# A change to a kernel

A Trainium2 kernel in raw Bass. Each change is traced through the code before it is run; then its result is given, and at the end why.

## The inputs

From the reference program:

~~~python
kernel_name = 'mk_conv_attn_hybrid_d2_conv_nhwc1024_r4_ac42e3'
~~~

The reference program's inputs, by name, type and shape:

~~~text
x: float32 [16, 16, 16, 256]
L0_conv_t: float32 [16]
L0_conv_weights1: float32 [16, 16, 16, 2]
L0_conv_ke_weights: float32 [4, 8, 32]
L0_conv_ke_bias: float32 [1, 1, 32]
L1_attn_W_q: float32 [256, 256]
L1_attn_W_k: float32 [256, 256]
L1_attn_W_v: float32 [256, 256]
L1_attn_W_o: float32 [256, 256]
L1_ffn_router_w: float32 [256, 8]
L1_ffn_w_fc: float32 [8, 256, 1024]
L1_ffn_w_proj: float32 [8, 1024, 256]
~~~

## The kernel

This version passes the check below. Parts that the changes do not touch are left out, as marked.

~~~python
from contextlib import ExitStack
import numpy as np
import concourse.bass as bass
from concourse import mybir
F32 = mybir.dt.float32
BF16 = mybir.dt.bfloat16
F32R = mybir.dt.float32r
I32 = mybir.dt.int32
ALU = mybir.AluOpType
ACT = mybir.ActivationFunctionType
AX_X = mybir.AxisListType.X
P = 128
B, HT, WI, D = 16, 16, 16, 256
TOK = B * HT * WI
SEQ = HT * WI
NT = TOK // P
DH = D // P
MODES = 16
MC = 2 * MODES
NG = WI * MC // P
HEADS, MIDCH = 4, 32
CHUNKS = 4
CB = B // CHUNKS
CT = CB * DH
GN_EPS, LN_EPS = 1e-5, 1e-5
E, DFF = 8, 1024
# ... lines 27 to 30 left out
PT = NT // PAIRS
WHERE = 64
# ... lines 33 to 44 left out
PI_LOW = 3.1415925
def two_pi_parts():
    parts, rest = [], TWO_PI
    for _ in range(3):
        step = 2.0 ** (np.floor(np.log2(rest)) - 8)
        parts.append(float(np.floor(rest / step) * step))
# ... lines 51 to 57 stand in the diff
    return [a[:, int(end - n):int(end)] for end, n in zip(ends, parts)]
def constants():
    l = np.arange(D)
    x = np.arange(MODES)
    angle = 2 * np.pi * np.outer(l, x) / D
    dft = np.stack([np.cos(angle), -np.sin(angle)], axis=-1).reshape(D, MC)
    weight = np.where(x == 0, 1.0, 2.0)[:, None] / D
    idft = np.stack([np.cos(angle.T) * weight, -np.sin(angle.T) * weight], axis=1).reshape(MC, D)
    same_mode = np.repeat(np.repeat(np.eye(MODES), 2, 0), 2, 1)
    c, c2 = np.arange(MC)[:, None] % 2, np.arange(MC)[None, :] % 2
    sign_r = np.where((c == 1) & (c2 == 0), -1.0, 1.0)
    sign_i = np.where((c == 0) & (c2 == 1), 1.0, -1.0)
    masks = np.stack([same_mode * sign_r, same_mode * sign_i, same_mode * (c == 0)], axis=1)
    masks = np.tile(masks, (4, 1, 1))
    q, k = np.arange(P)[:, None], np.arange(P)[None, :]
    causal = np.where(k <= q, 0.0, MASKED)
    half = MIDCH // 2
    steps = -np.float32(np.log(10000.0)) * np.arange(half, dtype=np.float32) / np.float32(half)
    freqs = np.exp(steps.astype(np.float64)).astype(np.float32)
    angles = np.stack([np.tile(freqs, 2), np.repeat([1.0, 0.0], half), np.repeat([0.0, 1.0], half)], axis=1)
    f = np.float32
    fill = np.zeros((P, 2, ROW), np.float32)
    fill.view(np.int32)[:, :, ROW_ID] = TOK + np.arange(2)[None, :] * P + np.arange(P)[:, None]
    ids = (np.arange(NT)[None, :] * P + np.arange(P)[:, None]).astype(np.int32)
    experts = np.stack([np.tile(E - np.arange(E), (P, PT, 1)), np.tile(REGION * np.arange(E), (P, PT, 1))], axis=1)
# ... lines 83 to 89 stand in the diff
def hybrid_block(nc, x_tok_d, x_ch_d, time_in_d, conv_in_d, w_in_d, attn_in_d, w_ffn_d, c_ident_d, c_idft_d, c_fill_d,
                 c_ids_d, c_numbers_d, out_d, slots_d):
    with ExitStack() as ctx:
        start = -(-nc.sbuf_base // 32) * 32
        ctx.enter_context(nc.sbuf_tensor("arena", [P, nc.sbuf_usable_end - start - 64], mybir.dt.uint8))
        filled = {}
# ... lines 96 to 113 left out
        def at(name, shape, dt=F32):
            return place("attention", name, shape, dt)
        def cv(name, shape, dt=F32):
            return place("conv", name, shape, dt)
# ... lines 118 to 121 left out
        def sem(name):
            return ctx.enter_context(nc.semaphore(name))
# ... lines 124 to 129 left out
        add_id = place("always", "add_id", [P, 2], I32)
        xc = cv("xc", [P, DH, TOK])
        time_in = cv("time_in", [MIDCH, sum(TIME_PARTS)])
        temb_rw, temb_iw, angles, t_row = split(time_in[:, :], TIME_PARTS)
        conv_in = cv("conv_in", [P, sum(CONV_PARTS)])
        mixr_w, mixi_w, masks, dft, group, bias = split(conv_in[:, :], CONV_PARTS)
# ... lines 136 to 141 stand in the diff
        mix_r = cv("mix_r", [P, NG, WI, MODES, 2])
        mix_i = cv("mix_i", [P, NG, WI, MODES, 2])
        mix_abs = cv("mix_abs", [P, WI, MODES, 2])
        sq = cv("sq", [P, NG * WI, 2])
        wsq = cv("wsq", [P, NG * WI])
        wabs = cv("wabs", [P, NG * WI])
        wabs_sum = cv("wabs_sum", [P, WI])
        ang = cv("ang", [MIDCH, 4, HT])
        emb = cv("emb", [MIDCH, HT])
        temb = cv("temb", [P, 2, HT])
        tsq = cv("tsq", [P, 2, HT])
        tpow = cv("tpow", [P, HT])
# ... lines 154 to 170 stand in the diff
        experts = experts.rearrange("p (n t e) -> p n t e", n=2, t=PT)
        router = router.rearrange("p (h e) -> p h e", h=DH)
        causal_16 = at("causal_16", [P, P], BF16)
        ident_16 = at("ident_16", [P, P], BF16)
        spec_parts = at("spec_parts", [3 * MC, SEQ], F32R)
        idft_parts = at("idft_parts", [3 * MC, D], F32R)
# ... lines 177 to 179 left out
        spec = at("spec", [MC, TOK])
        qk_w = at("qk_w", [P, DH, D])
        vo_w = at("vo_w", [P, DH, D])
# ... lines 183 to 187 left out
        xn_t = at("xn_t", [P, DH, SEQ])
        xn2_t = at("xn2_t", [P, DH, SEQ])
        g_t = at("g_t", [P, DH, SEQ])
# ... lines 191 to 207 left out
        before = at("before", [P, PT, E])
# ... lines 209 to 213 left out
        counts = at("counts", [P, 4, E])
# ... lines 215 to 228 left out
        psT1, psT2, psG, psV, psS, psP, psO, psI = banks = [ps(n) for n in (
            "psT1", "psT2", "psG", "psV", "psS", "psP", "psO", "psI")]
        ld_emb, ld_qkvo, ld_conv, ld_attn, ld_ident, ld_idft = (
            sem(n) for n in ("ld_emb", "ld_qkvo", "ld_conv", "ld_attn", "ld_ident", "ld_idft"))
        ld_x = [sem("ld_x_first"), sem("ld_x_rest")]
        ld_xc = [sem(f"ld_xc{c}") for c in range(CHUNKS)]
        emb_step, emb_ready, sin_ready, temb_mm, temb_step, temb_ready = (
            sem(n) for n in ("emb_step", "emb_ready", "sin_ready", "temb_mm", "temb_step", "temb_ready"))
# ... lines 237 to 244 stand in the diff
            sem(n) for n in ("spec_upper", "spec_upper_act", "idft_mm", "x1_ready", "xn_ready"))
        stats_ready, mv_ready, var_ready, rs_ready, shift_ready = (
            [sem(f"{n}{norm}") for norm in (1, 2)] for n in ("stats_ready", "mv_ready", "var_ready", "rs_ready", "shift_ready"))
        t1_mm, xnt_ready, g_mm, gt_ready, v_mm, v_ready, s_mm = (
            sem(n) for n in ("t1_mm", "xnt_ready", "g_mm", "gt_ready", "v_mm", "v_ready", "s_mm"))
        mask_ready, nmax_ready, probs_ready, pt_mm, pt_ready, pv_mm, rinv_ready = (
            sem(n) for n in ("mask_ready", "nmax_ready", "probs_ready", "pt_mm", "pt_ready", "pv_mm", "rinv_ready"))
        x2_ready, xn2_ready, t2_mm, xn2t_ready, r_mm, logits_ready = (
            sem(n) for n in ("x2_ready", "xn2_ready", "t2_mm", "xn2t_ready", "r_mm", "logits_ready"))
        power_ready = sem("power_ready")
        ld_route, ld_numbers, ids_ready, pick_step, ones_ready = (
            sem(n) for n in ("ld_route", "ld_numbers", "ids_ready", "pick_step", "ones_ready"))
        pool_passed, dve_passed, sp_passed, act_passed = (
            sem(n) for n in ("pool_passed", "dve_passed", "sp_passed", "act_passed"))
        top_step, gap_ready, ratio_ready, weights_ready, before_ready = (
            sem(n) for n in ("top_step", "gap_ready", "ratio_ready", "weights_ready", "before_ready"))
        where_mm, where_read, slot_step, slot_ready, x2_stored = (
            sem(n) for n in ("where_mm", "where_read", "slot_step", "slot_ready", "x2_stored"))
        scattered_early, scattered_ending = sem("scattered_early"), sem("scattered_ending")
        spec_lower = sem("spec_lower")
        wabs_summed, exp_loaded = sem("wabs_summed"), sem("exp_loaded")
        need_step, slots_complete, late_ready = sem("need_step"), sem("slots_complete"), sem("late_ready")
        rows_ready = sem("rows_ready")
        counts_mm, plan_step, plan_ready, filled_up, idle_stored = (
            sem(n) for n in ("counts_mm", "plan_step", "plan_ready", "filled_up", "idle_stored"))
        ld_w = sem("ld_w")
        xg_loaded, xg_t_mm, x_hi_ready, x_lo_ready, meta_read, up_mm, gelu_done, h_hi_ready, h_ready = (
            sem(n) for n in ("xg_loaded", "xg_t_mm", "x_hi_ready", "x_lo_ready", "meta_read", "up_mm", "gelu_done", "h_hi_ready", "h_ready"))
        fc_hi_ready, fc_lo_ready, pj_hi_ready, pj_lo_ready, down_mm, y_ready, id_ready, y_added = (
            sem(n) for n in ("fc_hi_ready", "fc_lo_ready", "pj_hi_ready", "pj_lo_ready", "down_mm", "y_ready", "id_ready", "y_added"))
# ... lines 275 to 280 stand in the diff
            return not isinstance(b, int) or b > 0
        def weights_in(eng, e):
            if e:
                eng.wait_ge(ld_w, 16 * e)
            eng.dma_start(w_ffn[:, (e + LATE) % E, :], w_ffn_d[e]).then_inc(ld_w, 16)
        def slots_there(eng):
# ... lines 287 to 320 left out
        def _(sp):
            sp.dma_start(time_in[:, :], time_in_d).then_inc(ld_emb, 16)
            sp.dma_start(conv_in[:, :], conv_in_d).then_inc(ld_conv, 16)
            for c in range(CHUNKS):
                n = TOK // CHUNKS
                sp.dma_start(xc[:, :, c * n:(c + 1) * n],
                             x_ch_d.rearrange("(h p) n -> p h n", p=P)[:, :, c * n:(c + 1) * n]).then_inc(ld_xc[c], 16)
            sp.dma_start(w_in[:, :, :, :], w_in_d).then_inc(ld_qkvo, 16)
            sp.dma_start(attn_in[:, :], attn_in_d).then_inc(ld_attn, 16)
            sp.dma_start(ident[:, :], c_ident_d).then_inc(ld_ident, 16)
            sp.dma_start(idft[:, :], c_idft_d).then_inc(ld_idft, 16)
            for n, at in enumerate((slice(0, NT // 4), slice(NT // 4, NT))):
                sp.dma_start(x[:, at, :], x_tok_d.rearrange("(n p) d -> p n d", p=P)[:, at, :]).then_inc(ld_x[n], 16)
            for dst, src in ((ids[:, :], c_ids_d), (fill[:, :, :], c_fill_d)):
                sp.dma_start(dst, src).then_inc(ld_route, 16)
            sp.dma_start(numbers[:, :, :], c_numbers_d).then_inc(ld_numbers, 16)
            sp.wait_ge(ld_route, 16 * 2)
            sp.dma_start(slots_d[IDLE_ROW:IDLE_ROW + GS].rearrange("(s p) r -> p s r", p=P), fill[:, :, :]).then_inc(idle_stored, 16)
            sp.dma_start(out_d[TOK:TOK + GS].rearrange("(s p) d -> p s d", p=P), fill[:, :, 0:D]).then_inc(x2_stored, 16)
            sp.wait_ge(mix_mm, NG)
# ... lines 341 to 346 stand in the diff
                sp.wait_ge(x2_ready, b * 2 + 2)
                sp.dma_start(out_d[bass.ds(b * SEQ, SEQ)].rearrange("(s p) d -> p s d", p=P),
                             x[:, bass.ds(b * 2, 2), :]).then_inc(x2_stored, 16)
            sp.wait_ge(plan_ready, 2)
            for e in range(E):
                at_row = sp.value_load(tail[0:1, e:e + 1], min_val=e * REGION, max_val=e * REGION + TOK)
                sp.dma_start(slots_d[bass.ds(at_row, GS)].rearrange("(s p) r -> p s r", p=P),
                             fill[:, :, :]).then_inc(filled_up, 16)
            after_attention(sp)
            slots_there(sp)
            sp.wait_ge(idle_stored, 16)
            sp.wait_ge(meta_read, 2)
            sp.wait_ge(xg_t_mm, 1)
            load_group(sp, 1)
            sp.wait_ge(late_ready, 1)
            for n in range(LATE):
                if n < LATE - 1:
                    behind = sp.value_load(late_need[0:1, n:n + 1], min_val=16, max_val=16 * LATE_BEHIND[n])
                    sp.wait_ge(xg_loaded, behind)
                    sp.sem_inc(sp_passed, 1)
                else:
                    sp.wait_ge(xg_loaded, 16 * LATE_BEHIND[n])
                weights_in(sp, E - LATE + n)
            sp.wait_ge(y_added, 32 * GROUPS)
        @block.gpsimd
        def _(pool):
# ... lines 373 to 390 stand in the diff
            pool.wait_ge(mix_built, 2 * NG + 1)
            nc.gpsimd.tensor_copy(idft_parts[2 * MC:, :], idft[:, :]).then_inc(idft_ready, 1)
            pool.wait_ge(idft_ready, 1)
            nc.gpsimd.tensor_tensor(idft_parts[MC:2 * MC, :], idft[:, :], idft_parts[0:MC, :].bitcast(F32),
                                    ALU.subtract).then_inc(idft_ready, 1)
            pool.wait_ge(idft_ready, 2)
            def gate():
                pool.sem_inc(pool_passed, 1)
            def rsqrt(b, norm):
                t = NORM_TILES[norm]
                pool.wait_ge(var_ready[norm], b + 1)
                nc.gpsimd.tensor_tensor(rs[:, t], rs[:, t], power[:, t], ALU.pow).then_inc(rs_ready[norm], 1)
            def split_spec(b):
                this = spec[:, bass.ds(b * SEQ, SEQ)]
                pool.wait_ge(idft_mm, b)
                gate()
                nc.gpsimd.tensor_copy(spec_parts[0:MC, :], this).then_inc(spec_upper, 1)
                pool.wait_ge(spec_upper, b + 1)
                gate()
                nc.gpsimd.tensor_tensor(spec_parts[2 * MC:, :], this, spec_parts[0:MC, :].bitcast(F32),
                                        ALU.subtract).then_inc(spec_lower, 1)
                pool.wait_ge(spec_lower, b + 1)
                gate()
            def scatter(b, s, n):
# ... lines 415 to 419 left out
                nc.gpsimd.indirect_dma_start(
                    slots_d, bass.IndirectOffsetOnAxis(ap=slot[:, j, n, t % PT:t % PT + 1], axis=0), rows[:, t, :],
# ... lines 422 to 440 left out
            def add(g):
# ... lines 442 to 449 left out
                for s in range(2):
                    nc.gpsimd.indirect_dma_start(
                        out_d, bass.IndirectOffsetOnAxis(ap=add_id[:, s:s + 1], axis=0), y[:, s, :], None,
                        compute_op=ALU.add).then_inc(y_added, 16)
            def proj_lower(g):
                e = pool.value_load(table[0:1, 0, bass.ds(g, 1)], min_val=0, max_val=E - 1)
                for a in range(2):
                    pool.wait_ge(pj_hi_ready, g * 2 + a + 1)
                    nc.gpsimd.tensor_tensor(
                        pj_lo[:, 4 * a:4 * a + 4, :],
                        w_ffn[:, bass.ds(e, 1), (2 + a) * DFF:(3 + a) * DFF].rearrange("p a (c d) -> p (a c) d", d=D),
                        pj_hi[:, 4 * a:4 * a + 4, :].bitcast(F32), ALU.subtract).then_inc(pj_lo_ready, 1)
# ... lines 462 to 466 left out
            add(0)
            with pool.Fori(2, GROUPS) as g:
                proj_lower(g)
                add(g - 1)
            add(GROUPS - 1)
        @block.scalar
# ... lines 473 to 495 stand in the diff
                act.wait_ge(t1_mm, b + 1)
                if later(b):
                    act.wait_ge(s_mm, b)
                copy(xn_t[:, :, :], psT1[:, :], xnt_ready)
            def keys_in(b):
# ... lines 501 to 507 left out
            def probs_out(b):
# ... lines 509 to 511 left out
                copy(p_t[:, :], psP[:, 0:3 * P], pt_ready)
# ... lines 513 to 522 left out
            def softmax(b):
# ... lines 524 to 527 left out
                nc.scalar.activation(p_b[:, 0:P], psS[:, 0:P], ACT.Exp, bias=nmax[:, 0:1],
                                     accum_out=rsum[:, 0:1]).then_inc(probs_ready, 1)
                nc.scalar.activation(p_b[:, P:3 * P], psS[:, P:3 * P], ACT.Exp, bias=nmax[:, 1:2],
                                     accum_out=rsum[:, 1:2]).then_inc(probs_ready, 1)
            def upper_spec(b):
                act.wait_ge(idft_mm, b)
                copy(spec_parts[MC:2 * MC, :], spec[:, bass.ds(b * SEQ, SEQ)], spec_upper_act)
# ... lines 535 to 586 left out
            def x_upper(g):
# ... lines 588 to 590 left out
                copy(x_hi[:, :, :], psS[:, :], x_hi_ready)
# ... lines 592 to 594 left out
            def outputs(g):
# ... lines 596 to 598 left out
                for s, bank in enumerate((psP, psO)):
                    nc.scalar.activation(y[:, s, :], bank[:, 0:D], ACT.Copy,
# ... lines 601 to 634 left out
        def _(dve):
# ... lines 636 to 646 left out
            link(v.tensor_scalar(a, t_row[:, :], angles[:, 0:1], None, ALU.mult))
            link(v.tensor_scalar(turns, a, 1 / TWO_PI, MAGIC, ALU.mult, ALU.add))
            link(v.tensor_scalar(turns, turns, MAGIC, None, ALU.subtract))
            for turn in two_pi_parts():
                link(v.scalar_tensor_tensor(a, turns, -turn, a, ALU.mult, ALU.add))
            link(v.tensor_scalar(a, a, PI_LOW, -PI_LOW, ALU.min, ALU.max))
# ... lines 653 to 663 stand in the diff
                    v.tensor_scalar(temb[:, c, :], psT1[:, c * HT:(c + 1) * HT], bias[:, c:c + 1], None,
                                    ALU.add).then_inc(temb_step, 1)
                dve.wait_ge(temb_step, 2)
# ... lines 667 to 720 stand in the diff
            for g in range(NG):
                dve.wait_ge(dft_mm, g + 1)
                for z, c in ((zr, 0), (zi, 1)):
                    v.tensor_tensor(z[:, g, :, :], banks[g][:, 0:B * HT],
                                    temb[:, c:c + 1, :].broadcast_to([P, B, HT]), ALU.mult).then_inc(z_ready, 1)
            dve.wait_ge(inv_ready, 1)
            for o in range(WI):
                og, j = o // 4, o % 4
                if j == 0:
                    dve.wait_ge(mix_mm, og + 1)
                quarter = slice(32 * j, 32 * j + 32)
                v.tensor_tensor(spec[:, :].rearrange("p (b t o) -> p b t o", b=B, o=WI)[:, :, :, o],
                                banks[4 + og][quarter, 0:B * HT],
                                inv[quarter, og * HT:(og + 1) * HT].unsqueeze(1).broadcast_to([32, B, HT]),
                                ALU.mult).then_inc(spec_ready, 1)
            def tiles_of(b):
                return x[:, bass.ds(b * 2, 2), :]
            def conv_out(b):
                dve.wait_ge(idft_mm, b + 1)
                v.tensor_tensor(tiles_of(b), psI[:, :], tiles_of(b), ALU.add).then_inc(x1_ready, 1)
            def sums_inverse(b):
                dve.wait_ge(probs_ready, b * 2 + 2)
                v.reciprocal(rinv[:, :], rsum[:, :]).then_inc(rinv_ready, 1)
            def attn_out(b):
# ... lines 745 to 747 left out
                for s in range(2):
                    v.scalar_tensor_tensor(x_in[:, s, :], psO[:, s * D:(s + 1) * D], rinv[:, s:s + 1], x_in[:, s, :],
                                           ALU.mult, ALU.add).then_inc(x2_ready, 1)
            def variances(b, norm):
# ... lines 752 to 755 left out
                for n in range(t.start, t.stop):
                    ins = v.bn_aggr(mv[:, n, :], st[:, n, :])
                ins.then_inc(mv_ready[norm], 1)
                dve.wait_ge(mv_ready[norm], b + 1)
                v.tensor_scalar(rs[:, t], mv[:, t, 1], LN_EPS, None, ALU.add).then_inc(var_ready[norm], 1)
            def shifts(b, norm):
                t = NORM_TILES[norm]
                dve.wait_ge(rs_ready[norm], b + 1)
                v.scalar_tensor_tensor(shift[:, t], mv[:, t, 0], -1.0, rs[:, t], ALU.mult, ALU.mult).then_inc(shift_ready[norm], 1)
            def highest(b):
# ... lines 766 to 768 left out
                v.tensor_reduce(nmax[:, 0:1], psS[:, 0:P], AX_X, ALU.max, negate=True)
                v.tensor_reduce(nmax[:, 1:2], psS[:, P:3 * P], AX_X, ALU.max, negate=True).then_inc(nmax_ready, 1)
            def wide(a):
                return a.unsqueeze(2).broadcast_to([P, PT, E])
            def logits_in(b, half, where_too):
# ... lines 774 to 776 left out
                v.tensor_copy(logits[:, 2 * half:2 * half + 2, :], psT2[:, 0:2 * E]).then_inc(logits_ready, 1)
            def pick(j, choices):
# ... lines 779 to 786 left out
                for n in choices:
                    then(v.tensor_reduce(best[:, n, :], left, AX_X, ALU.max))
# ... lines 789 to 799 left out
                v.tensor_tensor(gap[:, :], best[:, 1, :], best[:, 0, :], ALU.subtract).then_inc(gap_ready, 1)
                assert count[0] == STEPS
            def count_picks(j):
                if later(j):
                    dve.wait_ge(where_mm, j)
                    v.tensor_tensor(before[:, 0], before[:, PT - 1], picked[:, PT - 1], ALU.add).then_inc(before_ready, 1)
# ... lines 806 to 808 left out
                v.tensor_tensor(picked[:, :, :], hot[:, 0], hot[:, 1], ALU.add).then_inc(before_ready, 1)
                for t in range(1, PT):
                    dve.wait_ge(before_ready, j * (PT + 1) + t + 1)
                    v.tensor_tensor(before[:, t], before[:, t - 1], picked[:, t - 1], ALU.add).then_inc(before_ready, 1)
            def weigh(j):
# ... lines 814 to 823 left out
                v.tensor_tensor(part[:, 0], hot[:, 0], wide(pick_w[:, 0, :]), ALU.mult).then_inc(pick_step, 1)
# ... lines 825 to 827 left out
                v.tensor_tensor(rows[:, j * PT:(j + 1) * PT, ROW_W:ROW_W + E], part[:, 0], part[:, 1], ALU.add).then_inc(weights_ready, 1)
                dve.wait_ge(weights_ready, j + 1)
            def find_slots(j):
                dve.wait_ge(where_mm, j + 1)
                v.tensor_tensor(where[:, :, :], counts_bank(j)[:, WHERE:WHERE + PT * E], experts[:, 1], ALU.add).then_inc(where_read, 1)
                dve.wait_ge(where_read, j + 1)
                for n in range(PICKS):
                    v.tensor_tensor(part[:, n], hot[:, n], where[:, :, :], ALU.mult).then_inc(slot_step, 1)
                dve.wait_ge(slot_step, j * 3 + 2)
                v.tensor_reduce(slot_f[:, :, :], part[:, :, :, :], AX_X, ALU.add).then_inc(slot_step, 1)
                dve.wait_ge(slot_step, j * 3 + 3)
                v.tensor_copy(slot[:, j], slot_f[:, :, :]).then_inc(slot_ready, 1)
            def need_of_first():
                v.tensor_scalar(need[:, :], where[:, 0, 0:1], float(GS), -1.0,
                                ALU.is_ge, ALU.mult).then_inc(need_step, 1)
                dve.wait_ge(need_step, 1)
                v.tensor_scalar(need[:, :], need[:, :], 2.0, None, ALU.add).then_inc(need_step, 1)
# ... lines 845 to 889 left out
            dve.wait_ge(spec_ready, WI)
            v.tensor_copy(spec_parts[0:MC, :], spec[:, 0:SEQ]).then_inc(spec_upper, 1)
            v.tensor_copy(spec_parts[MC:2 * MC, :], spec[:, 0:SEQ]).then_inc(spec_upper_act, 1)
            dve.wait_ge(spec_upper, 1)
            v.tensor_tensor(spec_parts[2 * MC:, :], spec[:, 0:SEQ], spec_parts[0:MC, :].bitcast(F32),
                            ALU.subtract).then_inc(spec_lower, 1)
# ... lines 896 to 918 left out
            step(v.tensor_reduce(plan[:, 0, :], past[:, :, :], AX_X, ALU.add))
            step(v.tensor_reduce(plan[:, 1, :], past_end[:, :, :], AX_X, ALU.max))
            step(v.tensor_tensor(plan[:, 1, :], numbers[:, :, 0], plan[:, 1, :], ALU.subtract))
            step(v.tensor_scalar(plan[:, 2, :], plan[:, 0, :], float(E), float(GS), ALU.is_lt, ALU.mult))
            step(v.tensor_tensor(plan[:, 1, :], plan[:, 1, :], plan[:, 2, :], ALU.mult))
            step(v.scalar_tensor_tensor(plan[:, 1, :], plan[:, 0, :], float(REGION), plan[:, 1, :], ALU.mult, ALU.add))
# ... lines 925 to 927 left out
            step(v.tensor_scalar(plan[:, 2, :], plan[:, 3, :], float(E - LATE), float(-E), ALU.is_ge, ALU.mult))
            step(v.scalar_tensor_tensor(plan[:, 2, :], plan[:, 3, :], float(LATE), plan[:, 2, :], ALU.add, ALU.add))
            step(v.tensor_copy(table[:, 0, :], plan[:, 2, :]))
            step(v.tensor_scalar(plan[:, 3, :], plan[:, 3, :], 16.0, 16.0, ALU.mult, ALU.add))
# ... lines 932 to 935 left out
            step(v.tensor_scalar(behind_f[:, :], behind_f[:, :], 16.0, None, ALU.mult))
# ... lines 937 to 939 left out
            def lower(out, whole, upper, done):
                v.tensor_tensor(out, whole, upper.bitcast(F32), ALU.subtract).then_inc(done, 1)
# ... lines 942 to 946 left out
            def x_lower(g):
                dve.wait_ge(x_hi_ready, g + 1)
                lower(x_lo[:, :, :], psS[:, :].rearrange("p (h n) -> p h n", h=DH), x_hi[:, :, :], x_lo_ready)
# ... lines 950 to 980 left out
        def _(pe):
            mm = nc.tensor.matmul
            pe.wait_ge(ld_emb, 16)
            pe.wait_ge(sin_ready, 1)
            mm(psT1[:, 0:HT], temb_rw[:, :], emb[:, :], start=True, stop=True)
            mm(psT1[:, HT:2 * HT], temb_iw[:, :], emb[:, :], start=True, stop=True).then_inc(temb_mm, 1)
# ... lines 987 to 1004 stand in the diff
                                     xc[:, hh, :].rearrange("p (n i) -> p i n", i=WI)[:, 4 * g + j, cols],
# ... lines 1006 to 1030 stand in the diff
                            pe.wait_ge(z_ready, 2 * g + n + 1)
                        ins = mm(banks[4 + og][:, 0:B * HT],
                                 w[:, g, og * 4:(og + 1) * 4].rearrange("p o x c -> p (o x c)"),
                                 z[:, g].rearrange("p b t -> p (b t)"), start=(g == 0 and n == 0),
                                 stop=(g == NG - 1 and n == 1))
                ins.then_inc(mix_mm, 1)
            pe.wait_ge(ld_attn, 16)
            pe.wait_ge(ld_ident, 16)
            pe.wait_ge(idft_ready, 2)
            def idft_of(b):
# ... lines 1041 to 1044 left out
                for s in range(2):
                    ins = mm(psI[:, s * D:(s + 1) * D], spec_parts[:, s * P:(s + 1) * P], idft_parts[:, :], start=True, stop=True)
                ins.then_inc(idft_mm, 1)
            def transposes(b, rows_in, bank, ready, done, bank_read, pairs_read=None):
# ... lines 1049 to 1053 left out
                for hh in range(DH):
                    for s in range(2):
                        ins = nc.tensor.transpose(bank[:, hh * SEQ + s * P:hh * SEQ + (s + 1) * P],
                                                  rows_in[:, s, hh * P:(hh + 1) * P], ident[:, :])
                ins.then_inc(done, 1)
            def query_keys(b):
# ... lines 1060 to 1062 left out
                for a in range(DH):
                    for hh in range(DH):
                        ins = mm(psG[:, a * SEQ:(a + 1) * SEQ], qk_w[:, hh, a * P:(a + 1) * P], xn_t[:, hh, :],
                                 start=(hh == 0), stop=(hh == DH - 1))
                ins.then_inc(g_mm, 1)
            def values(b):
# ... lines 1069 to 1071 left out
                for s in range(2):
                    for hh in range(DH):
                        ins = mm(psV[:, s * D:(s + 1) * D], xn_t[:, hh, s * P:(s + 1) * P], vo_w[:, hh, :],
                                 start=(hh == 0), stop=(hh == DH - 1))
                ins.then_inc(v_mm, 1)
            def route(b):
                pe.wait_ge(xn2t_ready, b + 1)
                for s in range(2):
                    for hh in range(DH):
                        ins = mm(psT2[:, s * E:(s + 1) * E], xn2_t[:, hh, s * P:(s + 1) * P],
                                 router[:, hh, :], start=(hh == 0), stop=(hh == DH - 1))
                ins.then_inc(r_mm, 1)
            def count_before(j):
# ... lines 1085 to 1088 left out
                bank = counts_bank(j)[:, WHERE:WHERE + PT * E]
                mm(bank, counting[:, 0, :], picked[:, :, :], start=True, stop=False)
                mm(bank, counting[:, 1, :], before[:, :, :], start=False, stop=True).then_inc(where_mm, 1)
            def scores(b):
# ... lines 1093 to 1095 left out
                for s in range(2):
                    block = psS[:, s * P:(2 * s + 1) * P]
                    q = [g_t[:, hh, s * P:(s + 1) * P] for hh in range(DH)]
                    keys = [xn_t[:, hh, 0:(s + 1) * P] for hh in range(DH)]
                    mm(block, q[0], keys[0], start=True, stop=False)
                    mm(block[:, s * P:(s + 1) * P], ident_16[:, :], causal_16[:, :], start=False, stop=False)
                    ins = mm(block, q[1], keys[1], start=False, stop=True)
                ins.then_inc(s_mm, 1)
            def probs_t(b):
# ... lines 1105 to 1107 left out
                for n in range(3):
                    ins = nc.tensor.transpose(psP[:, n * P:(n + 1) * P], p_b[:, n * P:(n + 1) * P], ident[:, :])
                ins.then_inc(pt_mm, 1)
            def attend(b):
                pe.wait_ge(pt_ready, b + 1)
                pe.wait_ge(v_ready, b + 1)
                if later(b):
                    pe.wait_ge(x2_ready, b * 2)
                mm(psO[:, 0:D], p_t[:, 0:P], v_b[:, 0, :], start=True, stop=True)
                mm(psO[:, D:2 * D], p_t[:, P:2 * P], v_b[:, 0, :], start=True, stop=False)
                mm(psO[:, D:2 * D], p_t[:, 2 * P:3 * P], v_b[:, 1, :], start=False, stop=True).then_inc(pv_mm, 1)
            def pe_slot(k):
# ... lines 1120 to 1128 stand in the diff
                    probs_t(k - 1)
                if on(k):
                    values(k)
                if on(k - 1):
                    attend(k - 1)
                if on(k - 2):
                    transposes(k - 2, rows[:, 2 * k - 4:2 * k - 2, :], psT2, xn2_ready, t2_mm, logits_ready,
                               min((k - 3) // 2, EARLY_PAIRS) if k >= 5 else None)
                if on(k):
                    scores(k)
                if on(k + 1):
                    transposes(k + 1, xn, psT1, xn_ready, t1_mm, xnt_ready)
                if on(k - 2):
# ... lines 1142 to 1150 stand in the diff
            pe.wait_ge(where_read, PAIRS)
            mm(psS[:, 0:E], counting[:, 1, :], before[:, 0], start=True, stop=True).then_inc(counts_mm, 1)
            def three(w_hi, w_lo, m_hi, m_lo):
                return (w_hi, m_hi), (w_hi, m_lo), (w_lo, m_hi)
            def x_transposes(g):
                pe.wait_ge(xg_loaded, g * 16 + 16)
                if later(g):
                    pe.wait_ge(x_lo_ready, g)
                for hh in range(DH):
                    for s in range(2):
                        ins = nc.tensor.transpose(psS[:, hh * GS + s * P:hh * GS + (s + 1) * P],
                                                  xg[:, s, hh * P:(hh + 1) * P], ident[:, :])
                ins.then_inc(xg_t_mm, 1)
            def up(g, par):
                pe.wait_ge(x_lo_ready, g + 1)
                pe.wait_ge(fc_lo_ready, g * 2 + 2)
                for f in range(FC):
# ... lines 1168 to 1171 left out
                    for w, m in three(fc_hi[par], fc_lo[par], x_hi, x_lo):
                        for hh in range(DH):
                            ins = mm(banks[c][:, (f % 2) * GS:(f % 2 + 1) * GS], w[:, hh, f * P:(f + 1) * P], m[:, hh, :],
# ... lines 1175 to 1178 left out
            def down(g):
                if later(g):
                    pe.wait_ge(y_ready, g * 2)
                for f in range(FC):
# ... lines 1183 to 1186 left out
                    for s, bank in enumerate((psP, psO)):
                        for n, (w, m) in enumerate(three(h_hi, h_lo, pj_hi, pj_lo)):
                            ins = mm(bank[:, 0:D], w[:, f, s * P:(s + 1) * P], m[:, f, :],
# ... lines 1190 to 1199 left out
def laid_out(i):
    f = {n: np.asarray(a) for n, a in i.items()}
    flat = f["x"].reshape(TOK, D)
    w = f["L0_conv_weights1"]
    swapped = w[..., ::-1]
    mixr = np.stack([w, swapped], axis=3)
    mixi = np.stack([swapped, w], axis=3)
    def rows(a):
        return np.ascontiguousarray(a.transpose(0, 2, 3, 1, 4).reshape(NG, P, WI, 2).transpose(1, 0, 2, 3))
    ke = f["L0_conv_ke_weights"]
    temb_w = []
    for c in range(2):
        full = np.zeros((HEADS, MIDCH // HEADS, HEADS, MODES, 2), ke.dtype)
        for hd in range(HEADS):
            full[hd, :, hd] = ke[hd, :, c::2, None]
        temb_w.append(full.reshape(MIDCH, P))
    kb = f["L0_conv_ke_bias"].reshape(MODES, 2)
    bias = np.broadcast_to(kb[None, :, None, :], (4, MODES, 2, 2)).reshape(P, 2)
# ... lines 1218 to 1245 left out
~~~

## The check

Each version is built for the chip and then run in the instruction-level simulator with its race detector on. The run must end, and the outputs must be finite and agree with the reference within bounds. A version can fail by a data race, a semaphore race, a deadlock, NaN or inf, wrong values, a read of memory that it has not written, or a refusal by the build. The simulator fills memory that was never written with NaN and refuses most reads of bytes that still belong to an earlier tile.

## Change 1, to the kernel above

~~~diff
--- before.py
+++ after.py
@@ -51,7 +51,7 @@
         rest -= parts[-1]
     return parts + [float(np.float32(rest))]
 TIME_PARTS = (P, P, 3, HT)
-CONV_PARTS = (NG * WI * 2, NG * WI * 2, 3 * MC, DH * MC, P, 2)
+CONV_PARTS = (NG * WI * 2, NG * WI * 2, 3 * MC, DH * MC, 2 * P, 2)
 ATTN_PARTS = (P, P, 2 * P, 2 * PT * E, DH * E)
 def split(a, parts):
     ends = np.cumsum(parts)
@@ -83,7 +83,7 @@
     counting = np.stack([np.triu(np.ones((P, P)), 1), np.ones((P, P))], axis=1)
     numbers = np.broadcast_to(np.arange(GROUPS)[None, :, None], (P, GROUPS, E))
     return {
-        "dft": dft.astype(f), "masks": masks.astype(f), "group": np.kron(np.eye(P // 8), np.full((8, 8), 1 / 8)).astype(f),
+        "dft": dft.astype(f), "masks": masks.astype(f), "group": np.concatenate([np.kron(np.eye(P // 8), np.full((8, 8), 1 / n)) for n in (16, 8 * SEQ)], axis=1).astype(f),
         "angles": angles.astype(f), "causal": causal.astype(f), "counting": counting.astype(f), "experts": experts.astype(f),
         "ident": np.eye(P, dtype=f), "idft": idft.astype(f), "fill": fill, "ids": ids, "numbers": numbers.astype(f),
     }
@@ -136,6 +136,7 @@
         mixr_w, mixi_w = (a.rearrange("p (g o c) -> p g o c", g=NG, o=WI) for a in (mixr_w, mixi_w))
         masks = masks.rearrange("p (n m) -> p n m", n=3)
         dft = dft.rearrange("p (h m) -> p h m", h=DH)
+        group = group.rearrange("p (n q) -> p n q", n=2)
         idft = cv("idft", [MC, D])
         w_in = cv("w_in", [P, 4, DH, D])
         wq, wk, wv, wo_t = (w_in[:, n] for n in range(4))
@@ -154,17 +155,15 @@
         tabs = cv("tabs", [P, HT])
         inv = cv("inv", [P, NG * HT])
         gst = cv("gst", [P, CHUNKS, CT, 6])
-        gmv = cv("gmv", [P, CHUNKS, CT, 2])
-        ggm = cv("ggm", [P, CHUNKS, CT, 2])
+        gmu = cv("gmu", [P, CHUNKS, CT])
         gsq = cv("gsq", [P, CHUNKS, CT])
         gvar = cv("gvar", [P, CHUNKS, CT])
-        gsd = cv("gsd", [P, CHUNKS, CT])
         grs = cv("grs", [P, CHUNKS, CT])
         gnb = cv("gnb", [P, CHUNKS, CT])
         zr = at("zr", [P, NG, B, HT])
         zi = at("zi", [P, NG, B, HT])
         x = at("x", [P, NT, D])
-        power = at("power", [P, 4])
+        power = at("power", [P, 8])
         attn_in = at("attn_in", [P, sum(ATTN_PARTS)])
         ident_in, causal, counting, experts, router = split(attn_in[:, :], ATTN_PARTS)
         counting = counting.rearrange("p (n q) -> p n q", n=2)
@@ -237,8 +236,8 @@
         mix_built, wabs_step, wabs_ready, norm_mm, inv_step, inv_ready = (
             sem(n) for n in ("mix_built", "wabs_step", "wabs_ready", "norm_mm", "inv_step", "inv_ready"))
         qkvo_mm, qkvo_ready = sem("qkvo_mm"), sem("qkvo_ready")
-        gn_step, gn_stats, gn_mm, gn_var, gn_sd, gn_rs, gn_done, gn_done_dve = (
-            sem(n) for n in ("gn_step", "gn_stats", "gn_mm", "gn_var", "gn_sd", "gn_rs", "gn_done", "gn_done_dve"))
+        gn_raw, gn_stats, gn_mm, gn_sq, gn_var, gn_inv, gn_rs, gn_done, gn_done_dve = (
+            sem(n) for n in ("gn_raw", "gn_stats", "gn_mm", "gn_sq", "gn_var", "gn_inv", "gn_rs", "gn_done", "gn_done_dve"))
         dft_mm, z_ready, mix_mm, spec_ready = (sem(n) for n in ("dft_mm", "z_ready", "mix_mm", "spec_ready"))
         idft_step, idft_ready = sem("idft_step"), sem("idft_ready")
         spec_upper, spec_upper_act, idft_mm, x1_ready, xn_ready = (
@@ -275,6 +274,9 @@
         def gn_tile(c, n):
             at = (c * CB + n // DH) * SEQ
             return xc[:, n % DH, at:at + SEQ]
+        def gn_bank(c):
+            return (psS, psP)[c % 2]
+        GN_BY_DVE = 6
         def on(b):
             return not isinstance(b, int) or 0 <= b < B
         def later(b):
@@ -341,6 +343,7 @@
             sp.wait_ge(qkvo_mm, 2)
             sp.wait_ge(exp_loaded, 1)
             sp.wait_ge(spec_ready, WI)
+            sp.wait_ge(idft_ready, 2)
             for e in range(E - LATE):
                 weights_in(sp, e)
             with sp.Fori(0, B) as b:
@@ -373,18 +376,31 @@
             nc.gpsimd.memset(power[:, :], -0.5).then_inc(power_ready, 1)
             pool.wait_ge(power_ready, 1)
             pool.sem_inc(slots_complete, 1)
+            pool.wait_ge(emb_ready, 1)
             pool.wait_ge(ld_conv, 16)
-            for src, dst, m in ((mixr_w, mix_r, 0), (mixi_w, mix_i, 1)):
-                for g in range(NG):
-                    nc.gpsimd.tensor_tensor(
-                        dst[:, g], src[:, g].unsqueeze(2).broadcast_to([P, WI, MODES, 2]),
-                        masks[:, m].rearrange("p (a x c) -> p a x c", a=1, c=2).broadcast_to([P, WI, MODES, 2]),
-                        ALU.mult).then_inc(mix_built, 1)
+            def mixing(src, dst, m, g):
+                nc.gpsimd.tensor_tensor(
+                    dst[:, g], src[:, g].unsqueeze(2).broadcast_to([P, WI, MODES, 2]),
+                    masks[:, m].rearrange("p (a x c) -> p a x c", a=1, c=2).broadcast_to([P, WI, MODES, 2]),
+                    ALU.mult).then_inc(mix_built, 1)
+            def inverse_root(c):
+                pool.wait_ge(gn_var, c + 1)
+                nc.gpsimd.tensor_tensor(grs[:, c, :], gvar[:, c, :], power[:, :], ALU.pow).then_inc(gn_inv, 1)
+            for g in range(NG):
+                mixing(mixr_w, mix_r, 0, g)
+            inverse_root(0)
+            for g in range(2):
+                mixing(mixi_w, mix_i, 1, g)
+            inverse_root(1)
+            for g in range(2, NG):
+                mixing(mixi_w, mix_i, 1, g)
+            inverse_root(2)
             pool.wait_ge(wabs_summed, 1)
             nc.gpsimd.tensor_tensor(
                 mix_abs[:, :], wabs_sum[:, :].rearrange("p (o x c) -> p o x c", x=1, c=1).broadcast_to([P, WI, MODES, 2]),
                 masks[:, 2].rearrange("p (a x c) -> p a x c", a=1, c=2).broadcast_to([P, WI, MODES, 2]),
                 ALU.mult).then_inc(mix_built, 1)
+            inverse_root(3)
             pool.wait_ge(ld_idft, 16)
             nc.gpsimd.tensor_copy(idft_parts[0:MC, :], idft[:, :]).then_inc(idft_step, 1)
             pool.wait_ge(idft_step, 1)
@@ -473,23 +489,22 @@
         def _(act):
             act.wait_ge(emb_ready, 1)
             nc.scalar.activation(emb[:, :], ang[:, 0, :], ACT.Sin).then_inc(sin_ready, 1)
-            act.wait_ge(wabs_step, 2)
-            nc.scalar.activation(wabs[:, :], wsq[:, :], ACT.Sqrt).then_inc(wabs_ready, 1)
             act.wait_ge(temb_step, 4)
             nc.scalar.activation(tabs[:, :], tpow[:, :], ACT.Sqrt).then_inc(temb_ready, 1)
             for c in range(CHUNKS):
-                act.wait_ge(gn_var, c + 1)
-                nc.scalar.activation(gsd[:, c, :], gvar[:, c, :], ACT.Sqrt).then_inc(gn_sd, 1)
+                if c == 2:
+                    act.wait_ge(wabs_step, 2)
+                    nc.scalar.activation(wabs[:, :], wsq[:, :], ACT.Sqrt).then_inc(wabs_ready, 1)
                 act.wait_ge(gn_rs, c + 1)
-                for n in range(CT if c < CHUNKS - 1 else CT // 2):
+                for n in range(CT if c < CHUNKS - 1 else CT - GN_BY_DVE):
                     tile = gn_tile(c, n)
                     nc.scalar.activation(tile, tile, ACT.Identity, scale=grs[:, c, n:n + 1],
                                          bias=gnb[:, c, n:n + 1]).then_inc(gn_done, 1)
+            for n, (w, bank) in enumerate(((qk_w, psO), (vo_w, psI))):
+                act.wait_ge(qkvo_mm, n + 1)
+                nc.scalar.activation(w[:, :, :], bank[:, :], ACT.Copy).then_inc(qkvo_ready, 1)
             act.wait_ge(temb_ready, 1)
             nc.scalar.activation(tpow[:, :], tabs[:, :], ACT.Exp, scale=-1.0).then_inc(exp_loaded, 1)
-            for n, (w, bank) in enumerate(((qk_w, psS), (vo_w, psP))):
-                act.wait_ge(qkvo_mm, n + 1)
-                nc.scalar.activation(w[:, :, :], bank[:, :], ACT.Copy).then_inc(qkvo_ready, 1)
             def copy(out, src, done, **kw):
                 nc.scalar.activation(out, src, ACT.Copy, **kw).then_inc(done, 1)
             def normed_in(b):
@@ -653,11 +668,15 @@
             link(v.scalar_tensor_tensor(near, a, -1.0, a, ALU.mult, ALU.min))
             link(v.tensor_scalar(near, near, np.pi / 2, angles[:, 2:3], ALU.add, ALU.mult))
             v.scalar_tensor_tensor(a, a, angles[:, 1:2], near, ALU.mult, ALU.add).then_inc(emb_ready, 1)
-            dve.wait_ge(ld_conv, 16)
-            flat = mixr_w[:, :, :, :].rearrange("p g o c -> p (g o) c")
-            v.tensor_tensor(sq[:, :, :], flat, flat, ALU.mult).then_inc(wabs_step, 1)
-            dve.wait_ge(wabs_step, 1)
-            v.tensor_tensor(wsq[:, :], sq[:, :, 0], sq[:, :, 1], ALU.add).then_inc(wabs_step, 1)
+            def wabs_squares():
+                dve.wait_ge(ld_conv, 16)
+                flat = mixr_w[:, :, :, :].rearrange("p g o c -> p (g o) c")
+                v.tensor_tensor(sq[:, :, :], flat, flat, ALU.mult).then_inc(wabs_step, 1)
+                dve.wait_ge(wabs_step, 1)
+                v.tensor_tensor(wsq[:, :], sq[:, :, 0], sq[:, :, 1], ALU.add).then_inc(wabs_step, 1)
+            def wabs_total():
+                dve.wait_ge(wabs_ready, 1)
+                v.tensor_reduce(wabs_sum[:, :], wabs[:, :].rearrange("p (g o) -> p o g", g=NG), AX_X, ALU.add).then_inc(wabs_summed, 1)
             def time_weights():
                 dve.wait_ge(temb_mm, 1)
                 for c in range(2):
@@ -667,54 +686,57 @@
                 v.tensor_tensor(tsq[:, :, :], temb[:, :, :], temb[:, :, :], ALU.mult).then_inc(temb_step, 1)
                 dve.wait_ge(temb_step, 3)
                 v.tensor_tensor(tpow[:, :], tsq[:, 0, :], tsq[:, 1, :], ALU.add).then_inc(temb_step, 1)
-            gn_steps = [0]
-            def gn_link(ins):
-                gn_steps[0] += 1
-                ins.then_inc(gn_step, 1)
-                dve.wait_ge(gn_step, gn_steps[0])
-            def gn_statistics(c):
+            def gn_statistics(c, tiles):
                 dve.wait_ge(ld_xc[c], 16)
-                for n in range(CT):
+                for n in tiles:
                     ins = v.bn_stats(gst[:, c, n, :], gn_tile(c, n))
-                gn_link(ins)
-            def gn_moments(c):
-                for n in range(CT):
-                    ins = v.bn_aggr(gmv[:, c, n, :], gst[:, c, n, :])
-                gn_link(ins)
-                mean, var = gmv[:, c, :, 0], gmv[:, c, :, 1]
-                gn_link(v.tensor_tensor(gsq[:, c, :], mean, mean, ALU.mult))
-                v.tensor_tensor(var, var, gsq[:, c, :], ALU.add).then_inc(gn_stats, 1)
+                if n == CT - 1:
+                    ins.then_inc(gn_raw, 1)
+            def gn_squares(c):
+                dve.wait_ge(gn_raw, c + 1)
+                means, counts = gst[:, c, :, 1:6:3], gst[:, c, :, 0:6:3]
+                v.tensor_tensor(counts, means, means, ALU.mult).then_inc(gn_stats, 1)
             def gn_variance(c):
                 dve.wait_ge(gn_mm, c + 1)
-                gn_link(v.tensor_copy(ggm[:, c, :, :], psO[:, 0:2 * CT]))
-                gn_link(v.tensor_tensor(gsq[:, c, :], ggm[:, c, :, 0], ggm[:, c, :, 0], ALU.mult))
-                gn_link(v.tensor_tensor(gvar[:, c, :], ggm[:, c, :, 1], gsq[:, c, :], ALU.subtract))
-                v.tensor_scalar(gvar[:, c, :], gvar[:, c, :], GN_EPS, None, ALU.add).then_inc(gn_var, 1)
-            def gn_scale(c):
-                dve.wait_ge(gn_sd, c + 1)
-                gn_link(v.reciprocal(grs[:, c, :], gsd[:, c, :]))
-                v.scalar_tensor_tensor(gnb[:, c, :], ggm[:, c, :, 0], -1.0, grs[:, c, :], ALU.mult, ALU.mult).then_inc(gn_rs, 1)
-            gn_statistics(0)
-            gn_moments(0)
-            dve.wait_ge(wabs_ready, 1)
-            v.tensor_reduce(wabs_sum[:, :], wabs[:, :].rearrange("p (g o) -> p o g", g=NG), AX_X, ALU.add).then_inc(wabs_summed, 1)
+                bank = gn_bank(c)
+                v.tensor_copy(gmu[:, c, :], bank[:, CT:2 * CT]).then_inc(gn_sq, 1)
+                dve.wait_ge(gn_sq, 2 * c + 1)
+                v.tensor_tensor(gsq[:, c, :], bank[:, CT:2 * CT], gmu[:, c, :], ALU.mult).then_inc(gn_sq, 1)
+                dve.wait_ge(gn_sq, 2 * c + 2)
+                v.scalar_tensor_tensor(gvar[:, c, :], bank[:, 0:CT], GN_EPS, gsq[:, c, :], ALU.add,
+                                       ALU.subtract).then_inc(gn_var, 1)
+            def gn_shift(c):
+                dve.wait_ge(gn_inv, c + 1)
+                v.scalar_tensor_tensor(gnb[:, c, :], gmu[:, c, :], -1.0, grs[:, c, :], ALU.mult, ALU.mult).then_inc(gn_rs, 1)
+            gn_statistics(0, range(CT))
+            gn_squares(0)
             time_weights()
+            gn_variance(0)
             for c in range(1, CHUNKS):
-                gn_statistics(c)
-                gn_variance(c - 1)
-                gn_moments(c)
-                gn_scale(c - 1)
+                gn_statistics(c, range(4))
+                if c > 1:
+                    gn_variance(c - 1)
+                else:
+                    gn_shift(0)
+                gn_statistics(c, range(4, CT))
+                gn_squares(c)
+                if c > 1:
+                    gn_shift(c - 1)
+                if c == 1:
+                    wabs_squares()
+                if c == 2:
+                    wabs_total()
             gn_variance(CHUNKS - 1)
+            gn_shift(CHUNKS - 1)
+            dve.wait_ge(gn_rs, CHUNKS)
+            for n in range(CT - GN_BY_DVE, CT):
+                tile = gn_tile(CHUNKS - 1, n)
+                v.tensor_scalar(tile, tile, grs[:, CHUNKS - 1, n:n + 1], gnb[:, CHUNKS - 1, n:n + 1], ALU.mult,
+                                ALU.add).then_inc(gn_done_dve, 1)
             dve.wait_ge(norm_mm, 1)
-            v.tensor_scalar(inv[:, :], psI[:, 0:NG * HT], 1e-12, 1.0, ALU.add, ALU.max).then_inc(inv_step, 1)
+            v.tensor_scalar(inv[:, :], psS[:, 2 * CT:2 * CT + NG * HT], 1e-12, 1.0, ALU.add, ALU.max).then_inc(inv_step, 1)
             dve.wait_ge(inv_step, 1)
             v.reciprocal(inv[:, :], inv[:, :]).then_inc(inv_ready, 1)
-            gn_scale(CHUNKS - 1)
-            dve.wait_ge(gn_rs, CHUNKS)
-            for n in range(CT // 2, CT):
-                tile = gn_tile(CHUNKS - 1, n)
-                v.tensor_scalar(tile, tile, ggm[:, CHUNKS - 1, n, 0:1], grs[:, CHUNKS - 1, n:n + 1], ALU.subtract,
-                                ALU.mult).then_inc(gn_done_dve, 1)
             dve.wait_ge(ld_attn, 16)
             v.tensor_copy(causal_16[:, :], causal).then_inc(mask_ready, 1)
             v.tensor_copy(ident_16[:, :], ident_in).then_inc(mask_ready, 1)
@@ -987,18 +1009,23 @@
             pe.wait_ge(ld_conv, 16)
             def group_means(c):
                 pe.wait_ge(gn_stats, c + 1)
-                if c:
-                    pe.wait_ge(gn_var, c)
-                mm(psO[:, 0:2 * CT], group[:, :], gmv[:, c, :, :], start=True, stop=True).then_inc(gn_mm, 1)
+                if c > 1:
+                    pe.wait_ge(gn_var, c - 1)
+                bank = gn_bank(c)
+                for n in range(2):
+                    mm(bank[:, 0:2 * CT], group[:, 0, :], gst[:, c, :, 3 * n:3 * n + 2].rearrange("p n k -> p k n"),
+                       start=(n == 0), stop=False)
+                mm(bank[:, 0:CT], group[:, 1, :], gst[:, c, :, 2], start=False, stop=False)
+                mm(bank[:, 0:CT], group[:, 1, :], gst[:, c, :, 5], start=False, stop=True).then_inc(gn_mm, 1)
             def fold(w, m, bank):
                 for a in range(DH):
                     for e in range(DH):
                         ins = mm(bank[:, a * D:(a + 1) * D], w[:, e, a * P:(a + 1) * P], m[:, e, :],
                                  start=(e == 0), stop=(e == DH - 1))
                 ins.then_inc(qkvo_mm, 1)
-            def spectra(half):
+            def spectra(half, groups=range(NG)):
                 cols = slice(half * SEQ // 2, (half + 1) * SEQ // 2)
-                for g in range(NG):
+                for g in groups:
                     for j in range(4):
                         for hh in range(DH):
                             ins = mm(banks[g][32 * j:32 * j + 32, cols], dft[:, hh, :],
@@ -1006,25 +1033,35 @@
                                      start=(hh == 0), stop=(hh == DH - 1))
                     if half:
                         ins.then_inc(dft_mm, 1)
-            for c in range(CHUNKS - 1):
-                group_means(c)
-            pe.wait_ge(mix_built, 2 * NG + 1)
-            pe.wait_ge(temb_ready, 1)
-            for og in range(NG):
-                ins = mm(psI[:, og * HT:(og + 1) * HT],
-                         mix_abs[:, og * 4:(og + 1) * 4].rearrange("p o x c -> p (o x c)"), tabs[:, :],
-                         start=True, stop=True)
-            ins.then_inc(norm_mm, 1)
-            group_means(CHUNKS - 1)
+            def norms():
+                pe.wait_ge(mix_built, 2 * NG + 1)
+                pe.wait_ge(temb_ready, 1)
+                pe.wait_ge(gn_var, 3)
+                for og in range(NG):
+                    ins = mm(psS[:, 2 * CT + og * HT:2 * CT + (og + 1) * HT],
+                             mix_abs[:, og * 4:(og + 1) * 4].rearrange("p o x c -> p (o x c)"), tabs[:, :],
+                             start=True, stop=True)
+                ins.then_inc(norm_mm, 1)
+            group_means(0)
+            group_means(1)
+            pe.wait_ge(ld_qkvo, 16)
+            fold(wq, wk, psO)
+            group_means(2)
+            fold(wv, wo_t, psI)
             pe.wait_ge(temb_step, 2)
             pe.wait_ge(gn_done, 2 * CT)
-            spectra(0)
-            pe.wait_ge(gn_done, 3 * CT + CT // 2)
-            pe.wait_ge(gn_done_dve, CT // 2)
+            spectra(0, range(0, 2))
+            group_means(CHUNKS - 1)
+            spectra(0, range(2, NG))
+            norms()
+            pe.wait_ge(gn_done, 4 * CT - GN_BY_DVE)
+            pe.wait_ge(gn_done_dve, GN_BY_DVE)
             spectra(1)
-            pe.wait_ge(gn_var, CHUNKS)
+            pe.wait_ge(gn_rs, CHUNKS)
             pe.wait_ge(inv_step, 1)
             for og in range(NG):
+                if og >= 2:
+                    pe.wait_ge(qkvo_ready, og - 1)
                 for g in range(NG):
                     for n, (w, z) in enumerate(((mix_r, zr), (mix_i, zi))):
                         if og == 0:
@@ -1120,9 +1157,6 @@
                 odd, j = k % 2, (k - 4) // 2
                 if on(k + 1):
                     idft_of(k + 1)
-                if k == -1:
-                    fold(wv, wo_t, psP)
-                    pe.wait_ge(qkvo_ready, 2)
                 if on(k):
                     query_keys(k)
                 if on(k - 1):
@@ -1142,9 +1176,6 @@
                     route(k - 2)
                 if not odd and on_pair(j):
                     count_before(j)
-            pe.wait_ge(ld_qkvo, 16)
-            pe.wait_ge(spec_ready, 4)
-            fold(wq, wk, psS)
             pe.wait_ge(mask_ready, 2)
             run_attention(pe, pe_slot)
             pe.wait_ge(plan_step, 1)
~~~

### Trace

1. The diff, hunk by hunk.
 - `CONV_PARTS`: the `group` part grows from P to 2P columns.
 - `constants()`: `group` holds two block matrices, with 1/16 and 1/(8*SEQ).
 - `group` gains a 3-D view.
 - Tiles: `gmv`, `ggm`, `gsd` go, `gmu` comes, `power` grows from 4 to 8 columns.
 - Semaphores: `gn_step`, `gn_sd` go; `gn_raw`, `gn_sq`, `gn_inv` come.
 - Helpers: `gn_bank` (psS/psP) and `GN_BY_DVE = 6`.
 - SP: an added wait on `idft_ready` 2.
 - Pool: an `emb_ready` wait, mixing split around four `inverse_root` calls.
 - ACT: the `wabs` root moves into c == 2, the `gsd` root goes, the fold copies now read psO/psI and precede the Exp.
 - DVE: the `wabs` squares become a function called later, and the group norm is rewritten.
 - PE: group means in four matmuls, folds moved early, norms in psS, waits on `qkvo_ready`, old folds removed.

2. Arithmetic of the statistics. CT = 4*2 = 8. The slices `1:6:3` and `0:6:3` pick entries 1,4 (means) and 0,3 (counts), so the squares overwrite the counts. For n = 0 the matmul takes entries 0,1 and for n = 1 entries 3,4, giving mean-square in columns 0:8 and mean in 8:16. If entries 2 and 5 are sums of squared deviations, the last two matmuls add them over 8*256 samples. With 1/16 over 8 channels and two halves, the sum is E[x²]. `(bank + GN_EPS) - gsq` is then variance plus eps, and power -0.5 gives the inverse root. The values agree with the old route.

3. Accumulation. Does the narrow accumulate in columns 0:8 disturb 8:16? Only the first matmul has `start=True`; the rest add where the bits are set, as the Trainium skill's PSUM page states. Columns 8:16 never see `stop=True` from a matmul that writes them, but that page says `last_mm` has no observable effect on hardware. The reads follow `gn_mm`, carried by the last matmul, and matmuls complete in order.

4. PSUM banks. c = 0 and 2 use psS, 1 and 3 psP. c = 2 waits `gn_var` 1, c = 3 waits `gn_var` 2. `norms` waits `gn_var` 3 before writing psS columns 16:80. Mixing og = 0 writes psS after `inv_step` 1; og = 1 writes psP after `gn_rs` 4, which follows `gn_variance(3)`. og = 2 waits `qkvo_ready` 1 for psO, og = 3 waits 2 for psI. The bank reuse is closed by these waits.

5. Deadlock by hand.
 - DVE c = 1: `gn_shift(0)` needs `gn_inv` 1, which Pool gives after four mixings.
 - c = 2: `gn_variance(1)` needs `gn_mm` 2 (PE's second call), then `gn_shift(1)` gives `gn_rs` 2. ACT finishes c = 1 and takes `wabs_step` 2, already given at c = 1, so `wabs_total` gets `wabs_ready`.
 - c = 3: `gn_shift(2)` needs `gn_inv` 3, placed by Pool before `wabs_summed`. `gn_shift(3)` needs `gn_inv` 4, after `mix_abs`.
 - PE reaches `group_means(3)` once `gn_done` is 16 and `gn_stats` is 4.
 - ACT totals 24+2 = 26 = 4*8-6, and DVE gives 6.
No cycle appears.

6. Operands and orders. `grs` is written by Pool; ACT reads it after `gn_rs`, whose producer waited on `gn_inv`. The Pool pow reads SBUF only; `power` is filled with a wait on `power_ready`, and 8 columns match `gvar[:, c, :]`. `rsqrt` still slices `power[:, t]` within its columns. DVE's `gsq` and `gvar` instructions each have one PSUM input. Tiles 2..7 of the last chunk belong to DVE and 0..1 to ACT. Net tile sizes: conv_in +512 B, gmv/ggm/gsd -640 B, gmu +128 B, power +16 B, about 16 B per partition.

7. Removed PE waits. `spec_ready` 4 and the fold at k == -1 are gone. `qkvo_ready` 2 is met at og = 3, so `query_keys` has its weights. psS reads by `spec` must precede `scores(0)`; the idft path depends on `spec_parts`, built after `dve.wait_ge(spec_ready, WI)`. The waits inside `idft_of` are in left-out lines; the printed lines show no fault there.

8. The moved wait on DVE. The old code had, right after the angle chain, `dve.wait_ge(ld_conv, 16)`, and only then statistics and `time_weights()`. The new code puts that wait inside `wabs_squares()`, called at c == 1. What does DVE read from `conv_in` earlier? `time_weights` runs after `gn_squares(0)` and executes `v.tensor_scalar(temb[:, c, :], psT1[:, c * HT:(c + 1) * HT], bias[:, c:c + 1], ...)`. `bias` is the last part of `split(conv_in[:, :], CONV_PARTS)`, written by SP's DMA that increments `ld_conv`.

9. Does another wait carry that order? Before this read DVE waits on `ld_xc[0]`, `gn_raw` 1 and `temb_mm` 1, besides the time chain. `temb_mm` comes from PE after `ld_emb` and `sin_ready`; PE's `pe.wait_ge(ld_conv, 16)` stands after those matmuls. `sin_ready` follows `emb_ready`, from DVE itself. Pool's `ld_conv` wait has no increment that DVE has waited for by then: `gn_inv` is first awaited in `gn_shift(0)`, later. `gn_variance(0)`, whose `gn_mm` would carry PE's `ld_conv` wait, is also after `time_weights()`.

10. Does `ld_xc[0]` help, being issued on the same SP queue after `conv_in`? The Trainium skill's DMA page says completion is not FIFO per issuing engine: a later DMA reaching its full count says nothing of an earlier one's data. So the DMA write of `conv_in` and DVE's read of `bias` are unordered. In time the earlier load probably lands first, but nothing enforces it. Left-out lines 636-646 are the angle preamble; no printed line supplies this wait.

11. Weighing. Banks, counters, values and liveness close. The remaining fault is the unordered read of `bias` in `time_weights`, present on every schedule as a missing edge. The forecast is a data race; the doubt is whether the detector takes queue order of the two SP loads as an order, in which case the version would pass.

Verdict before the run: it fails with a data race (chance of passing: 30 in 100).

### Result

The version passed the check. It also gave the right result on a Trainium2 chip.

## Why change 1 passed

A near version failed with a data race:

~~~text
RaceCondition: Single-core race (core 0)
WRITE(w_ffn_134) without proper synchronization with prior op READ(idft_59) which is Pool instruction #22, but this WRITE is only synchronized with Pool instructions through #19. The current op is SDMA packets on HWDGE queue of SP (qSPDynamicHW) engines 0,1,2,3,4,5,6,7,8,9,10,11,12,13,14,15 (#19 on engine 0).
Prior Instruction I-405 :  PL TensorTensor wait:S[idft_ready]>=1 out=[dt.float32r@idft_parts_89_set+8192:[[256, 32], [1, 256]]] in=[dt.float32@idft_59_set:[[256, 32], [1, 256]], dt.float32@idft_parts_89_set:[[256, 32], [1, 256]]] op=AluOpType.subtract  update:S[idft_ready]++1
[cut]
~~~

From that version to this one:

~~~diff
--- before.py
+++ after.py
@@ -344,4 +344,5 @@
             sp.wait_ge(exp_loaded, 1)
             sp.wait_ge(spec_ready, WI)
+            sp.wait_ge(idft_ready, 2)
             for e in range(E - LATE):
                 weights_in(sp, e)
~~~

The place most easily broken is the reuse of memory by the expert weights. `weights_in(sp, e)` writes `w_ffn`, and the near version's message reports that write as conflicting with Pool's read of `idft`, so the two evidently share bytes. The message fixes the rule: the DMA needs a synchronization path from that read, and it had one only through Pool #19.

In the kernel before the change `sp.wait_ge(qkvo_mm, 2)` carried the path. Both folds ran on PE after `pe.wait_ge(idft_ready, 2)`, so two folds done meant that Pool's split of `idft` was done. The change moves both folds ahead of that wait. The remaining SP waits, `mix_mm`, `exp_loaded` and `spec_ready`, do not depend on the split. They reach Pool only as far as `inverse_root(3)`, through `gn_inv` and `gn_rs`; that is likely #19, since three `idft` reads follow it and the last is #22.

The added `sp.wait_ge(idft_ready, 2)` is the only line that differs from the near version. The second increment of `idft_ready` comes from the subtract named in the message, and that subtract is the last of the three reads. Pool waits for `idft_step` 1 and `idft_ready` 1 between them, so value 2 covers all three.

The trace in hindsight. Step 10 went wrong. It quoted "completion is not FIFO per issuing engine" without the condition on the same page: the failing example is a later DMA on fewer engines. The page also says that a semaphore increment lands only after every earlier write from its SDMA engine. `xc[:, :, c * n:(c + 1) * n]` and its source both start with 128 partitions, so by the page's rule k = 16. `ld_xc[0]` at 16 therefore covers the earlier `conv_in` load on all 16 engines, and `dve.wait_ge(ld_xc[c], 16)` closes the read of `bias`. Step 11's "missing edge" falls with it, and the passing version has no such fault.

The real risk was not visited. Step 1 listed SP's added wait, but no step asked why it was needed. Step 7 followed the moved folds only through `qkvo_ready` to `query_keys`, not to `sp.wait_ge(qkvo_mm, 2)`. The semaphore totals of step 5 and the bank columns of step 4 stand.

To carry over. When a semaphore's producer moves earlier on its engine, check every waiter for an order it got only from waits that used to precede the producer. Before calling a read of an earlier DMA's data unordered, check whether a later, already awaited DMA from the same queue covers all 16 engines.
